# A change to a kernel

A Trainium2 kernel in raw Bass for eight cores. Each change is traced through the code before it is run; then its result is given, and at the end why.

## The inputs

The reference program's inputs, by name, type and shape, before any split over the cores:

~~~text
L0_attn_a_x: float32 [4, 512, 256]
L0_attn_a_qkv_w: float32 [16, 48]
L0_attn_a_conv_w0: float32 [8, 1, 3, 3]
L0_attn_a_conv_b0: float32 [8]
L0_attn_a_conv_w1: float32 [8, 1, 3, 3]
L0_attn_a_conv_b1: float32 [8]
L0_attn_a_proj_w: float32 [16, 16]
L0_attn_a_proj_b: float32 [16]
L0_attn_a_ln_w: float32 [16]
L0_attn_a_ln_b: float32 [16]
L0_attn_b_w_qkv: float32 [768, 256]
L0_attn_b_b_qkv: float32 [768]
L0_ffn_gate_W_packed: int32 [2048, 128]
L0_ffn_gate_scales: float32 [2048, 8]
L0_ffn_up_W_packed: int32 [2048, 128]
L0_ffn_up_scales: float32 [2048, 8]
L0_ffn_down_W_packed: int32 [256, 1024]
L0_ffn_down_scales: float32 [256, 64]
~~~

## The kernel

This version passes the check below. Parts that the changes do not touch are left out, as marked.

~~~python
from contextlib import ExitStack
import numpy as np
import concourse.bass as bass
from concourse import mybir
P = 128
CORES = 8
PAIR = 2
ROWS, D = 512, 256
RT = ROWS // P
OWN = ROWS // PAIR
QT = OWN // P
GRP = 32
OGRP = GRP // PAIR
KT = D // P
CH = 16
HCH = CH // 2
WIN = 8
# ... lines 18 to 23 left out
NH, HD = 16, 16
# ... lines 25 to 28 left out
EPS = 1e-5
# ... lines 30 to 34 left out
MAX_EXP = 8
MQK, MKQ = 2 * P, P // PAIR
# ... lines 37 to 39 left out
C_COS = C_MKQ + MKQ
C_SIN = C_COS + ROWS
C_BOTH = C_SIN + ROWS
# ... lines 43 to 55 left out
constants_set clock_words_set blocks_ready second_blocks_ready conv_bias_ready conv_bias_projected conv_bias_taken
raw_scales_in scale_max_ready scale_max_turned scale_max_spread scale_max_all scale_max_taken
var_ready rstd_ready xn_ready xt_ready xt_evacuated xt_lo_ready
dve_chain pool_chain
# ... lines 60 to 66 stand in the diff
b_qk_projected b_rope_sum b_rope_ready b_hi_ready b_lo_ready b_max_row_in
b_picked b_picked_out b_spilled0 b_spilled1 b_spilled2 b_spilled3 b_stacked0 b_stacked1 b_heads_set
b_v_ready b_v_out b_vhi_ready b_vlo_ready b_qk_ready b_max_taken b_max_scaled b_max_t_ready b_max_hi b_max_lo
b_max_in0 b_max_in1 b_kq_ready b_exp_ready b_phi_ready b_plo_ready b_plo_shared b_av_done
# ... lines 71 to 75 left out
def program(nc, x, x_rows, a_qkv_blocks, a_shifted_blocks, a_proj_blocks, a_taps, a_conv_bias, a_proj_w, a_rows,
            b_qkv_t, b_bias_t, bv_row, ring_rows, head_picks, gate_words, gate_scale_t, up_words,
            up_scale_t, down_words, down_scale_t, consts, scratch, spill, out):
    f32, f16, bf16, i32 = mybir.dt.float32, mybir.dt.float16, mybir.dt.bfloat16, mybir.dt.int32
# ... lines 80 to 82 left out
    AX = mybir.AxisListType
    ctx = ExitStack()
    with ctx:
        def sb(name, shape, dt=f32):
            return ctx.enter_context(nc.sbuf_tensor(name, shape, dt))
# ... lines 88 to 94 left out
        cos_t = con[:, C_COS:C_COS + ROWS]
        sin_t = con[:, C_SIN:C_SIN + ROWS]
        both_parts = con[:, C_BOTH:C_BOTH + OUT]
        masks = sb("masks", [P, P + MQK + MKQ], bf16)
        eye_bf, mask_qk, mask_kq = masks[:, 0:P], masks[:, P:P + MQK], masks[:, P + MQK:P + MQK + MKQ]
# ... lines 100 to 130 left out
        half_neg = sb("half_neg", [P, RT])
        row_memory = sb("row_memory", [P, 4 * RT * D])
        X, xn = (row_memory[:, n * RT * D:(n + 1) * RT * D].rearrange("p (j d) -> p j d", j=RT) for n in range(2))
# ... lines 134 to 145 left out
        def part(shape, dt=f32):
            n = int(np.prod(shape[1:]))
            size = n * mybir.dt.size(dt) // 4
            at = arena_at[0]
            arena_at[0] = at + size
            assert arena_at[0] <= TEMPS_AT + 3 * RT * D
            v = arena[0:shape[0], at:at + size]
            if dt != f32:
                v = v.bitcast(dt)
            names = "abcd"[:len(shape) - 1]
            if len(names) == 1:
                return v
            return v.rearrange(f"p ({' '.join(names)}) -> p {' '.join(names)}",
                               **{k: n for k, n in zip(names, shape[1:])})
# ... lines 160 to 164 left out
            def link(ins):
                count[0] += 1
                ins.then_inc(sem, 1)
                eng.wait_ge(sem, count[0])
            return link
        def ln_gather(dve, link, tiles):
# ... lines 171 to 174 left out
            nc.vector.tensor_scalar(veps[:, here], mv[:, here, 1], EPS, 2.0 ** (-2 * X_EXP), ALU.add, ALU.mult
                                    ).then_inc(s["var_ready"], 1)
        def ln_root(pool, tiles, n=0):
            pool.wait_ge(s["var_ready"], n + 1)
            here = slice(tiles[0], tiles[-1] + 1)
            nc.gpsimd.tensor_tensor(rstd[:, here], veps[:, here], half_neg[:, here], ALU.pow).then_inc(s["rstd_ready"], 1)
        def ln_apply(dve, src, tiles, n=0):
            dve.wait_ge(s["rstd_ready"], n + 1)
            for j in tiles:
                nc.vector.tensor_scalar(xn[:, j, :], src[:, j, :], mv[:, j, 0:1], rstd[:, j:j + 1],
                                        ALU.subtract, ALU.mult).then_inc(s["xn_ready"], 1)
        def keep_clock(o, count):
            for _ in range(count):
                nc.tensor.matmul(o, w_hi[0][:, F - P:F], w_hi[0][:, F - ROWS:F], start=True, stop=True)
# ... lines 189 to 199 left out
        xna = sb("xna", [P, RT, D])
        a_back = xna
        a_stats = sb("a_stats", [P, RT, 6])
        a_mv = sb("a_mv", [P, RT, 2])
        a_veps = sb("a_veps", [P, RT])
        a_rstd = sb("a_rstd", [P, RT])
        score = [sb(f"score{br}", [P, WG, WIN, WIN]) for br in range(2)]
        smx = [sb(f"smx{br}", [P, WG * WIN]) for br in range(2)]
        rsum = [sb(f"rsum{br}", [P, WG, WIN]) for br in range(2)]
# ... lines 209 to 215 stand in the diff
        arena_at[0] = 0
        R = 3
        gl = [part([P, ROWS]) for _ in range(2)]
        inter = [part([P, ROWS]) for _ in range(R)]
        ih = [part([P, ROWS], f16) for _ in range(R)]
        il = [part([P, ROWS], f16) for _ in range(R)]
# ... lines 222 to 224 left out
        prod = [part([P, HCH, WG, WIN * WIN]) for _ in range(2)]
        flat = prod[0].rearrange("p a b c -> p (a b c)")
        att, att2, tok = (flat[:, n * RT * D:(n + 1) * RT * D] for n in range(3))
        codes, scale = zip(*((part([P, F], u8), part([P, F])) for _ in range(3)))
# ... lines 229 to 232 left out
        qkv_rows = part([P, WG, 4, BLK])
        qk_cols = part([P, 2, WG, HCH, WIN])
        v_cols = part([P, WIN, 2, BLK])
        arena_at[0] = TEMPS_AT
        xta = part([P, KT, ROWS])
        xtp = part([P, WIN, HALVES, ROWS // WIN])
        xbr = [part([P, WG, WIN, HCH]) for _ in range(2)]
        arena_at[0] = TEMPS_AT
        brt = part([P, HALVES, ROWS])
# ... lines 242 to 271 left out
        def decode_values(dve, n):
            m, c2 = PIECES[n]
            dve.wait_ge(s["codes_decoded"], n + 1)
            dve.wait_ge(s[f"scales_in{n}"], 16)
            if n >= 2:
                dve.wait_ge(s["weight_lo_ready"], n - 1)
            g = scale[m][:, c2 * PIECE:(c2 + 1) * PIECE].unsqueeze(1).broadcast_to([P, 2, PIECE])
            nc.vector.scalar_tensor_tensor(wf[n % 2][:].rearrange("p (e n) -> p e n", e=2), mag[n % 2][:],
                                           rpow2[:, m:m + 1], g, ALU.mult, ALU.mult
                                           ).then_inc(s["weight_f32_ready"], 1)
# ... lines 282 to 301 left out
        def halve(dve, stage):
            for n in HALVED[stage]:
# ... lines 304 to 306 left out
                nc.vector.tensor_tensor(lower, lower, upper, ALU.add).then_inc(s["a_halved"], 1)
# ... lines 308 to 327 left out
        def add_attention(dve, n):
            dve.wait_ge(s["x_rows_in"], 16)
            dve.wait_ge(s[f"a_back{n}"], 16 * QT)
            for j in range(n * QT, (n + 1) * QT):
                nc.vector.tensor_tensor(X[:, j], X[:, j], a_back[:, j], ALU.add).then_inc(s["x_taken"], 1)
        def prepare():
            with nc.Block() as block:
                @block.sync
                def _(sp):
# ... lines 337 to 342 left out
                    def attn_a(dst, src):
                        sp.dma_start(dst, src).then_inc(s["attn_a_weights_in"], 16)
                    for j in range(RT):
                        sp.dma_start(X[:, j], x[0, j * P:(j + 1) * P]).then_inc(s[f"a_x_in{j}"], 16)
                    sp.dma_start(con[:, 0:C_COS], consts[:, 0:C_COS]).then_inc(s["consts_in"], 16)
# ... lines 348 to 354 left out
                    for m, words in enumerate((gate_words, up_words, down_words)):
                        sp.dma_start(codes[m], words).then_inc(s[f"codes_in{m}"], 16)
                    for n in range(len(PIECES)):
                        load_scale(n)
                    sp.dma_start(con[:, C_COS:], consts[:, C_COS:]).then_inc(s["tables_in"], 16)
                    sp.dma_start(bqk[:].rearrange("p a b c -> p (a b c)"), b_bias_t
                                 ).then_inc(s["attn_b_weights_in"], 16)
                    sp.dma_start(picks[:].rearrange("p n w l m -> p (n w l m)"), head_picks
                                 ).then_inc(s["attn_b_weights_in"], 16)
                    sp.dma_start(bv[:].rearrange("p a b -> p (a b)"), bv_row.unsqueeze(0).broadcast_to([P, NH * HD])
                                 ).then_inc(s["attn_b_weights_in"], 16)
                    sp.wait_ge(s["a_xn_ready"], RT)
                    sp.dma_start(X, x_rows.rearrange("(j p) w -> p j w", p=P)).then_inc(s["x_rows_in"], 16)
                    t4 = tok.rearrange("p (j c w) -> p j c w", j=RT, c=CH)
                    back = scratch.rearrange("c (q w) -> c q w", w=D)
                    for j in range(QT):
                        dst = scratch[:, j * P * CH:(j + 1) * P * CH].rearrange("c (p w) -> p c w", w=CH)
                        sp.wait_ge(s["a_tok_ready"], j + 1)
                        sp.dma_start(dst, t4[:, j]).then_inc(s[f"a_stored{j // QT}"], 16)
                    for o in range(PAIR):
                        sp.wait_ge(s[f"a_stored{o}"], 16 * QT)
                        for t in range(QT):
                            sp.dma_start(a_back[:, QT * o + t],
                                         back[t * CH // QT:(t + 1) * CH // QT, o * OGRP:(o + 1) * OGRP]
                                         ).then_inc(s[f"a_back{o}"], 16)
                    sp.wait_ge(s["x_rows_in"], 16)
                    sp.wait_ge(s["tables_in"], 16)
                    sp.wait_ge(s["attn_b_weights_in"], 16 * 3)
                @block.gpsimd
                def _(pool):
                    nc.gpsimd.memset(half_neg[:], -0.5).then_inc(s["constants_set"], 1)
# ... lines 386 to 388 left out
                    for n in range(2):
                        pool.wait_ge(s["a_var_ready"], n + 1)
                        here = slice(n * QT, (n + 1) * QT)
                        nc.gpsimd.tensor_tensor(a_rstd[:, here], a_veps[:, here], half_neg[:, here], ALU.pow
                                                ).then_inc(s["a_rstd_ready"], 1)
                    pool.wait_ge(s["a_xt_ready"], 1)
                    pool.wait_ge(s["attn_a_weights_in"], 16 * 5)
# ... lines 396 to 407 stand in the diff
                    blocks = a_qkv_blocks.rearrange("p (b w t c) -> p b w t c", b=2, w=3, c=HCH)
                    act.wait_ge(s["a_x_in0"], 16)
                    act.dma_start(shifted[:].rearrange("p a b c -> p (a b c)"), a_shifted_blocks
                                  ).then_inc(s["a_first_weights_in"], 16)
                    act.dma_start(conv[:].rearrange("p a b c -> p (a b c)"),
                                  a_taps.unsqueeze(0).broadcast_to([P, 2 * 3 * HCH])
# ... lines 414 to 451 left out
                    for m in range(2):
                        act.wait_ge(s["a_proj_ready"], m + 1)
                        h = slice(m * RT * D // 2, (m + 1) * RT * D // 2)
                        nc.scalar.activation(att2[:, h], bank(2 + m), ACT.Square).then_inc(s["a_sq_ready"], 1)
                    t4 = tok.rearrange("p (j c w) -> p j c w", j=RT, c=CH)
                    for j in range(QT, RT):
                        act.wait_ge(s["a_tok_ready"], j + 1)
                        act.dma_start(scratch[:, j * P * CH:(j + 1) * P * CH].rearrange("c (p w) -> p c w", w=CH), t4[:, j]
                                      ).then_inc(s[f"a_stored{j // QT}"], 16)
# ... lines 461 to 463 left out
                def _(pe):
# ... lines 465 to 467 left out
                    for j in range(RT):
                        pe.wait_ge(s["a_xn_ready"], j + 1)
# ... lines 470 to 570 left out
                def _(dve):
                    link = chain(dve, s["dve_chain"])
                    nc.vector.memset(w_hi[0][:, F - ROWS:F], 0.0).then_inc(s["clock_words_set"], 1)
                    def taps_of(br, tap):
                        return conv[:, br, tap, :].unsqueeze(1).broadcast_to([P, WIN, HCH])
                    for n in range(2):
                        these = range(n * QT, (n + 1) * QT)
                        for j in these:
                            dve.wait_ge(s[f"a_x_in{j}"], 16)
                            ins = nc.vector.bn_stats(a_stats[:, j, :], X[:, j, :])
                        link(ins)
                        for j in these:
                            ins = nc.vector.bn_aggr(a_mv[:, j, :], a_stats[:, j, :])
                        link(ins)
# ... lines 585 to 590 stand in the diff
                    link(ins)
# ... lines 592 to 603 stand in the diff
                    ins.then_inc(s["second_blocks_ready"], 1)
                    nc.vector.tensor_copy(conv_bias_wide[:], conv_bias[:].broadcast_to([CH, P])
                                          ).then_inc(s["conv_bias_ready"], 1)
                    def scale_max_own():
                        dve.wait_ge(s["scale_max_turned"], 1)
                        link(nc.vector.tensor_reduce(smax_own[:], bank(4)[0:3, 0:P], AX.X, ALU.max))
                        nc.vector.tensor_scalar(smax_diag[:], ident[0:3, 0:3], smax_own[:, 0:1], None, ALU.mult
                                                ).then_inc(s["scale_max_spread"], 1)
                    def take_projected():
                        dve.wait_ge(s["conv_bias_projected"], 1)
                        nc.vector.tensor_tensor(pb_, pb_, bank(5)[:, 0:CH], ALU.add).then_inc(s["conv_bias_taken"], 1)
# ... lines 615 to 617 left out
                    def centre_projection():
                        dve.wait_ge(s["conv_bias_taken"], 1)
                        for rows, w, mean in ((bdp[:], WIN, centre[:]),
                                              (pb_.unsqueeze(1), 1, centre[:, 0:1])):
                            n = rows.shape[0]
                            link(nc.vector.tensor_reduce(mean, rows, AX.X, ALU.add))
                            link(nc.vector.tensor_scalar(mean, mean, -1.0 / CH, None, ALU.mult))
                            link(nc.vector.tensor_tensor(rows, rows, mean.unsqueeze(2).broadcast_to([n, w, CH]), ALU.add))
                        link(nc.vector.tensor_tensor(pb_w[:], pb_, lw, ALU.mult))
                        nc.vector.tensor_tensor(bdp_w[:], bdp[:], lw.unsqueeze(1).broadcast_to([P, WIN, CH]), ALU.mult)
                        for wide_, row in ((pb_wide[:], pb_), (pb_wide_w, pb_w[:])):
                            ins = nc.vector.tensor_copy(wide_.rearrange("p (t c) -> p t c", c=CH),
                                                        row.unsqueeze(1).broadcast_to([P, ROWS // CH, CH]))
                        ins.then_inc(s["pb_wide_ready"], 1)
                    def scale_powers():
                        dve.wait_ge(s["scale_max_taken"], 1)
                        link(nc.vector.tensor_scalar(pow2[:].bitcast(i32), gmax[:].bitcast(i32), 0x7F800000, None,
                                                     ALU.bitwise_and))
                        link(nc.vector.reciprocal(rpow2[:], pow2[:]))
                        link(nc.vector.tensor_scalar(rpow2[:], rpow2[:], 2.0 ** (W_EXP + 14), None, ALU.mult))
                    def softmax(br):
                        s64 = score[br][:].rearrange("p g i j -> p (g i) j")
                        S = bank(br).rearrange("p (w j) -> p w j", j=WIN)
                        dve.wait_ge(s["a_summed"], 4 * (br + 1))
                        link(nc.vector.tensor_reduce(smx[br][:], S, AX.X, ALU.max))
                        nc.vector.tensor_tensor(s64, S, smx[br][:].unsqueeze(2).broadcast_to([P, WG * WIN, WIN]),
                                                ALU.subtract).then_inc(s["a_score_shifted"], 1)
# ... lines 645 to 672 left out
                    link(nc.vector.tensor_copy(masks[:], con[:, C_ID:C_ID + P + MQK + MKQ]))
                    back = 2.0 ** -(X_EXP + W_EXP)
                    link(nc.vector.tensor_scalar(c_ge[:], pow2[:, 0:1], back, None, ALU.mult))
                    link(nc.vector.tensor_scalar(c_in[:], rpow2[:, 0:1], 2.0 ** (I_EXP - X_EXP - 2 * W_EXP - 14), None,
                                                 ALU.mult))
                    link(nc.vector.tensor_tensor(c_dn[:], pow2[:, 0:1], pow2[:, 1:2], ALU.mult))
                    link(nc.vector.tensor_scalar(c_dn[:], c_dn[:], pow2[:, 2:3], 2.0 ** -(W_EXP + I_EXP),
                                                 ALU.mult, ALU.mult))
                    dve.wait_ge(s["attn_b_weights_in"], 16 * 3)
                    link(nc.vector.tensor_scalar(bqk[:], bqk[:], 2.0 ** (X_EXP + WB_EXP), None, ALU.mult))
                    TH = RT * CH // 2
                    full = [P, TH, CH]
                    def half_of(t, m):
                        return t[:, m * RT * D // 2:(m + 1) * RT * D // 2].rearrange("p (t c) -> p t c", c=CH)
# ... lines 687 to 692 left out
                    ins.then_inc(s["a_second_t_out"], 1)
                    decode_values(dve, 0)
                    decode_codes(dve, link, 1)
# ... lines 696 to 710 stand in the diff
                            nc.vector.tensor_tensor(
                                tok.rearrange("p (j c w) -> p j w c", j=RT, c=CH)[:, j],
# ... lines 713 to 718 stand in the diff
                    decode_values(dve, 2)
                    weight_lo(dve, 2)
                    add_attention(dve, 0)
            nc.all_engine_barrier(sems_to_clear=stage_signals)
# ... lines 723 to 726 left out
        def feed_forward(last):
            rows = OWN if last else ROWS
            tiles = rows // P
            parts = [range(tiles)] if last else [range(QT), range(QT, RT)]
            G = ROWS // rows
# ... lines 732 to 735 left out
            with nc.Block() as block:
                @block.sync
                def _(sp):
                    if not last:
                        sp.dma_start(wb32, b_qkv_t.rearrange("(k p) w n -> p k (w n)", p=P)
                                     ).then_inc(s["b_weights_f32_in"], 16)
                        sp.wait_ge(s["b_weights_f32_in"], 16)
                    if last:
                        sp.wait_ge(s["f_done"], tiles)
                        sp.dma_start(out.rearrange("(j p) w -> p j w", p=P), xn[:, 0:tiles]
                                     ).then_inc(s["x_out_stored"], 16)
                        sp.wait_ge(s["x_out_stored"], 16)
                @block.gpsimd
                def _(pool):
# ... lines 750 to 752 left out
                def _(act):
# ... lines 754 to 784 left out
                def _(pe):
                    transpose_rows(pe, lambda r, kt: r.rearrange("p (m k) -> p k m", k=KT)[:, kt],
                                   4 if last else 9, parts)
                    def hidden(m, i, o, part=None):
                        cols = slice(0, rows) if part is None else slice(part[0] * P, (part[-1] + 1) * P)
                        for g in range(G):
                            n = 0
                            for w, xx, ready in ((w_hi[m], xh, "xt_evacuated"), (w_lo[m], xh, None),
                                                 (w_hi[m], xl, "xt_lo_ready")):
                                for kt in range(KT):
                                    if i == m == g == 0 and ready:
                                        pe.wait_ge(s[ready], KT * parts.index(part) + kt + 1)
# ... lines 797 to 845 left out
                def _(dve):
# ... lines 847 to 858 left out
                    for n, these in enumerate(parts):
                        cols = slice(these[0] * P, (these[-1] + 1) * P)
                        for kt in range(KT):
                            dve.wait_ge(s["xt_evacuated"], KT * n + kt + 1)
                            nc.vector.tensor_tensor(xl[:, kt, cols], turned_bank(n, kt)[:, cols], xh[:, kt, cols],
                                                    ALU.subtract).then_inc(s["xt_lo_ready"], 1)
                    def inter_lo(i):
# ... lines 866 to 868 left out
                        nc.vector.tensor_tensor(il[i % R], inter[i % R], ih[i % R], ALU.subtract
                                                ).then_inc(s["inter_lo_ready"], 1)
                    for i in range(NST):
                        if not last and i in LATE_AT:
                            decode_codes(dve, link, LATE_AT[i])
                            decode_values(dve, LATE_AT[i])
# ... lines 875 to 878 left out
                        if not last and 0 <= i - 1 - WB_AT < WB_PIECES:
                            n = i - 1 - WB_AT
                            dve.wait_ge(s["wb_hi_ready"], n + 1)
                            nc.vector.scalar_tensor_tensor(wb_piece(wb_parts[1], n), wb_piece(wb32, n), 2.0 ** WB_EXP,
                                                           wb_piece(wb_parts[0], n), ALU.mult, ALU.subtract
# ... lines 884 to 888 left out
                        nc.vector.scalar_tensor_tensor(inter[i % R], gl[i % 2], c_in[:, 0:1],
                                                       up_bank(i), ALU.mult, ALU.mult
                                                       ).then_inc(s["inter_ready"], 1)
                    inter_lo(NST - 1)
                    for j in range(tiles):
                        dve.wait_ge(s["down_finished"], j // per_bank + 1)
                        nc.vector.scalar_tensor_tensor((xn if last else X)[:, j], down_tile(j), c_dn[:, 0:1], X[:, j],
                                                       ALU.mult, ALU.add).then_inc(s["f_done"], 1)
                        if not last and j:
                            dve.wait_ge(s["f_done"], j)
                            nc.vector.bn_stats(stats[:, j - 1, :], X[:, j - 1, :])
                    if not last:
                        dve.wait_ge(s["f_done"], RT)
# ... lines 902 to 909 stand in the diff
        rh = part([P, 4, ROWS], f16)
        rl = part([P, 4, ROWS], f16)
        def turn_bank(t, swap):
# ... lines 913 to 915 left out
        def wide(which):
            return ROWS if which else OWN
# ... lines 918 to 923 left out
        vf = part([P, RT, NH, HD])
        pt = [part([P, STRIPS]) for _ in range(PR)]
        ph = [part([P, STRIPS], f16) for _ in range(PR)]
        pl = [part([P, STRIPS], f16) for _ in range(PR)]
        ot = [row_memory[:, 2 * RT * D + n * ROWS:2 * RT * D + (n + 1) * ROWS] for n in range(2)]
        nmax = sb("nmax", [P, NH * QT])
        mxh = sb("mxh", [2 * QT, 2, 2, P], f16)
        rec = sb("rec", [P, QT, NH // 2])
        osc = sb("osc", [P, QT, NH // 2, HD])
# ... lines 933 to 944 left out
        def out_bank(h):
            return bank(2 + h)[:, 0:QT * NH // 4 * OUT]
        def column_bank():
            return bank(4, 2)
        def attention_b():
# ... lines 950 to 956 stand in the diff
                        rows = slice(HD * first % P, P)
                        for lo, src, ready in ((0, rh, "b_hi_ready"), (1, rl, "b_lo_ready")):
                            sp.wait_ge(s[ready], t + 1)
                            sp.dma_start(spill[which, first:HG * (g + 1), lo, :, 0:wide(which)],
                                         src[rows, t, 0:wide(which)]).then_inc(s[f"b_spilled{t}"], 16)
                    def stack(t):
                        g, which = turn_of(t)
                        heads = slice((PICKED, HG)[g], HG * (g + 1))
                        sp.wait_ge(s[f"b_spilled{t}"], 32)
                        stacked = s[f"b_stacked{g}"]
                        both = spill[which, heads, :, :, 0:wide(which)].rearrange("n l c r -> (l c) n r")
                        dst = (qs, ks)[which]
                        sp.dma_start(dst[0:2 * HD, heads, :], both).then_inc(stacked, 16)
                        if which:
                            sp.dma_start(dst[2 * HD:4 * HD, heads, :], both).then_inc(stacked, 16)
                        else:
                            for c, lo in ((2, 1), (3, 0)):
                                sp.dma_start(dst[HD * c:HD * c + HD, heads, :],
                                             spill[which, heads, lo, :, 0:wide(which)].rearrange("n c r -> c n r")
# ... lines 976 to 980 left out
                    def max_row(q):
                        max_in = s[f"b_max_in{q % 2}"]
                        if q >= 2:
# ... lines 984 to 990 stand in the diff
                    max_row(1)
                    spill_out(3)
                    stack(2)
# ... lines 994 to 997 left out
                def _(pool):
# ... lines 999 to 1003 left out
                    for t in range(4):
                        if t == 2:
                            pool.wait_ge(s["b_vhi_ready"], 1)
                            nc.gpsimd.tensor_tensor(va[:, :, :, HD:2 * HD], vf, va[:, :, :, 0:HD], ALU.subtract
# ... lines 1008 to 1010 left out
                        nc.gpsimd.tensor_tensor(rl[:, t, 0:w], qf[:, t, 0:w], rh[:, t, 0:w], ALU.subtract
                                                ).then_inc(s["b_lo_ready"], 1)
                    for n in range(NH):
# ... lines 1014 to 1016 left out
                        mine = slice(0, STRIPS // 2 if n >= NH - SHARED else STRIPS)
                        nc.gpsimd.tensor_tensor(pl[n % PR][:, mine], pt[n % PR][:, mine], ph[n % PR][:, mine], ALU.subtract
                                                ).then_inc(s["b_plo_ready"], 1)
                @block.scalar
                def _(act):
# ... lines 1022 to 1044 left out
                    def probabilities(n):
# ... lines 1046 to 1048 left out
                        nc.scalar.activation(pt[n % PR], column_bank()[:, 0:STRIPS], ACT.Exp,
                                             scale=float(HD) ** -0.5).then_inc(s["b_exp_ready"], 1)
# ... lines 1051 to 1055 left out
                    def weighted_out(p):
# ... lines 1057 to 1059 left out
                        nc.scalar.copy(ot[p % 2][:, 0:OWN], bank(6 + p % 2)[:, 0:OWN]).then_inc(s["b_o_out"], 1)
# ... lines 1061 to 1077 left out
                def _(pe):
# ... lines 1079 to 1103 left out
                    for k, (which, n) in enumerate(PICK_ORDER):
                        pe.wait_ge(s["b_rope_sum"], 4 if which and n >= 2 else 2)
                        w = wide(which)
                        for m in range(1 if which else 2):
                            for lo, (src, ready) in enumerate(((rh, "b_hi_ready"), (rl, "b_lo_ready"))):
                                pe.wait_ge(s[ready], 1 if which else 2)
                                ins = nc.tensor.matmul(pick_bank(which, n)[0:4 * HD, m * w:(m + 1) * w],
                                                       picks[:, n + m, which, lo, :], src[:, 1 - which, 0:w],
                                                       start=lo == 0, stop=lo == 1)
                        ins.then_inc(s["b_picked"], 1)
                    def row_scores(n):
# ... lines 1115 to 1119 left out
                            pe.wait_ge(s["b_stacked1"], 16 * 5)
                        S = bank(score_base(n), ring)
                        for k, (t, (o, w)) in enumerate(QK_STRIP.items()):
                            if n >= 1 and (n >= LEAD or n % 2 == 0 or n == 3):
# ... lines 1124 to 1130 stand in the diff
                                             ).then_inc(s["b_qk_ready"], 1)
                    def max_turn(q):
                        pe.wait_ge(s["b_max_scaled"], q + 1)
                        if q >= 3:
                            pe.wait_ge(s["b_max_lo"], q)
                        nc.tensor.transpose(max_bank(q)[0:2 * QT, 0:P],
                                            nmax[:, 2 * QT * q:2 * QT * (q + 1)], ident
                                            ).then_inc(s["b_max_t_ready"], 1)
                    def column_scores(n):
                        if n:
                            pe.wait_ge(s["b_exp_ready"], n)
                        S = column_bank()
                        if n in FILLED:
                            keep_clock(S[:, 0:ROWS], FILLED[n])
# ... lines 1145 to 1152 stand in the diff
                        ins.then_inc(s["b_kq_ready"], 1)
                    def values(n):
                        p, r = divmod(n, 2)
# ... lines 1156 to 1162 left out
                        for t in range(RT):
                            o, w = KQ_STRIP[t]
                            for x, part_ in enumerate((ph, pl)):
                                ins = nc.tensor.matmul(bank(6 + p % 2)[OW * r:OW * r + OW, t * MKQ:OWN],
# ... lines 1167 to 1170 left out
                    def turn(p):
                        pe.wait_ge(s["b_o_out"], p + 1)
                        for j in range(QT):
                            o = (j * NH // 4 + p % (NH // 4)) * OUT
                            ins = nc.tensor.matmul(out_bank(p // (NH // 4))[:, o:o + OUT],
# ... lines 1176 to 1181 stand in the diff
                    project(2, (0,))
                    max_turn(0)
# ... lines 1184 to 1190 stand in the diff
                    column_scores(1)
                    max_turn(1)
                    for n in range(steps):
# ... lines 1194 to 1211 left out
                def _(dve):
                    link = chain(dve, s["dve_chain"])
                    ln_gather(dve, link, range(RT))
                    ln_apply(dve, X, range(RT))
                    for kt in range(KT):
                        dve.wait_ge(s["xt_evacuated"], kt + 1)
                        nc.vector.tensor_tensor(in_order(xl[:, kt, :]), by_core(bank(6 + kt)),
                                                in_order(xh[:, kt, :]), ALU.subtract
                                                ).then_inc(s["xt_lo_ready"], 1)
                    def rope(t):
                        g, which = turn_of(t)
                        w = wide(which)
                        for swap, (dst, table) in enumerate(((qf, cos_t), (rsin, sin_t))):
# ... lines 1225 to 1229 left out
                            nc.vector.scalar_tensor_tensor(o, src, bqk[:, which, swap, g:g + 1], tab,
                                                           ALU.add, ALU.mult).then_inc(s["b_rope_sum"], 1)
# ... lines 1232 to 1245 left out
                    def maxima(n):
                        for k, (t, (o, w)) in enumerate(QK_STRIP.items()):
                            dve.wait_ge(s["b_qk_ready"], QT * n + k + 1)
# ... lines 1249 to 1251 left out
                        if n % 2:
                            m = nmax[:, QT * (n - 1):QT * (n + 1)]
                            dve.wait_ge(s["b_max_taken"], QT * (n + 1))
                            nc.vector.tensor_scalar(m, m, 2.0 ** -MAX_EXP, None, ALU.mult
                                                    ).then_inc(s["b_max_scaled"], 1)
                    def max_lo(q):
# ... lines 1258 to 1260 left out
                        nc.vector.tensor_tensor(mxh[:, q % 2, 1, :], max_bank(q)[0:2 * QT, 0:P],
                                                mxh[:, q % 2, 0, :], ALU.subtract).then_inc(s["b_max_lo"], 1)
# ... lines 1263 to 1284 left out
                    for n in range(NH - SHARED, NH):
# ... lines 1286 to 1288 left out
                        nc.vector.tensor_tensor(pl[n % PR][:, mine], pt[n % PR][:, mine], ph[n % PR][:, mine],
                                                ALU.subtract).then_inc(s["b_plo_shared"], 1)
# ... lines 1291 to 1322 left out
def head_picks():
    picks = np.zeros((P, PICKED, 2, 2, 4, HD), np.float16)
    d = np.arange(HD)
    for n in range(PICKED):
        for which, order in enumerate(((0, 1, 1, 0), (0, 1, 0, 1))):
            for c, lo in enumerate(order):
                picks[HD * n + d, n, which, lo, c, d] = 1
    return picks.reshape(P, -1)
def kernel(**inputs):
    import concourse.bacc as bacc
    from concourse.bass_utils import run_bass_kernel_spmd
    given = {n: np.asarray(v) for n, v in inputs.items()}
    a, f = "L0_attn_a_", "L0_ffn_"
    arrays = {"x": np.ascontiguousarray(given[a + "x"])}
    w, pw = given[a + "qkv_w"], given[a + "proj_w"]
    blocks = np.zeros((WIN, CH, 2, 3, WIN, HCH), w.dtype)
    shifted = np.zeros((WIN, CH, 3, WIN, HCH), w.dtype)
    proj = np.zeros((2, WIN, HCH, WIN, CH), pw.dtype)
# ... lines 1341 to 1348 left out
    arrays["a_qkv_blocks"] = columns.reshape(P, -1)
    arrays["a_shifted_blocks"] = shifted.reshape(P, -1)
    arrays["a_proj_blocks"] = proj.reshape(P, -1)
    arrays["a_taps"] = np.stack([given[a + "conv_w0"][:, 0, 1, :].T, given[a + "conv_w1"][:, 0, :, 1].T]).reshape(-1)
    arrays["a_conv_bias"] = np.concatenate([given[a + "conv_b0"], given[a + "conv_b1"]]).reshape(CH, 1)
    arrays["a_proj_w"] = np.ascontiguousarray(pw)
    arrays["a_rows"] = np.concatenate([given[a + n] for n in ("proj_b", "ln_w", "ln_b")])
    w = given["L0_attn_b_w_qkv"].reshape(NH, 3, HD, D).transpose(3, 1, 0, 2).reshape(D, 3, NH * HD)
    bias = given["L0_attn_b_b_qkv"].reshape(2, HG, 3, HD)
    swapped = np.arange(NH * HD).reshape(NH, 2, HD // 2)[:, ::-1].reshape(-1)
    arrays["b_qkv_t"] = np.ascontiguousarray(
        np.stack([w[:, 0], w[:, 0][:, swapped], w[:, 1], w[:, 1][:, swapped], w[:, 2]], 1))
# ... lines 1361 to 1367 stand in the diff
    def by_pair(t, rows):
        return t.T.reshape(NCH // 2, rows, D).swapaxes(0, 1).reshape(rows, F)
    def low_bytes(t):
        t = np.ascontiguousarray(t.reshape(P, QUARTERS, 2, PIECE // 2).swapaxes(2, 3)).reshape(P, F)
        return np.ascontiguousarray(t.view(np.uint8).reshape(P, F, t.dtype.itemsize)[:, :, 0])
    for n in MATRICES:
        w, sc = given[f + n + "_W_packed"], given[f + n + "_scales"]
        w, sc = (by_pair(w, P), by_pair(sc, D // QB)) if n == "down" else (by_chunk(w), by_chunk(sc))
        arrays[n + "_words"], arrays[n + "_scale_t"] = low_bytes(w), np.ascontiguousarray(sc)
    x = arrays.pop("x")
    per_core = []
    for core in range(CORES):
        b, half = divmod(core, PAIR)
        place = (np.arange(GRP) + OGRP * half) % GRP
        grouped = x[b].reshape(CH, GRP, D)[:, place]
        per_core.append({
            "x": np.ascontiguousarray(x[b].reshape(GRP, CH, D)[place]).reshape(1, ROWS, D),
            "x_rows": np.ascontiguousarray(grouped.reshape(CH, PAIR, OGRP, D).transpose(1, 0, 2, 3)).reshape(ROWS, D),
            **arrays,
# ... lines 1387 to 1390 left out
    scratch = nc.dram_tensor("scratch", (CH, ROWS * CH), mybir.dt.float32, kind="Internal").ap()
    spill = nc.dram_tensor("spill", (2, NH, 2, HD, ROWS), mybir.dt.float16, kind="Internal").ap()
    out = nc.dram_tensor("out_dram", (OWN, D), mybir.dt.float32, kind="ExternalOutput").ap()
# ... lines 1394 to 1397 left out
    return np.stack([np.concatenate(own[PAIR * b:PAIR * b + PAIR], 1).reshape(ROWS, D)
                     for b in range(CORES // PAIR)])
~~~

## The check

Each version is built for the chip and then run in the instruction-level simulator with its race detector on. The run must end, and the outputs must be finite and agree with the reference within bounds. A version can fail by a data race, a semaphore race, a deadlock, NaN or inf, wrong values, a read of memory that it has not written, or a refusal by the build. The simulator fills memory that was never written with NaN and refuses most reads of bytes that still belong to an earlier tile. The race detector takes semaphore waits and drains, with what follows from them, as order. Queue order serves between TensorE's matmuls and transposes, except in the row-tile case below; on another engine it does not order a compute instruction's write after an earlier compute instruction's read, whatever the distance. It also counts as data races, when nothing orders them, two engines on one PSUM bank and 32-partition quadrant, reads included; two matmuls from different row tiles of one tiling mode into one bank and quadrant; and two Pool instructions in which different Q7 cores both read or both write the same 16 partitions, the cores being counted from each operand's start partition. A wait on an engine's compute instruction covers its earlier compute instructions. Most reads of SBUF or PSUM bytes last written under another tensor's name are refused, padding included.

## Change 1, to the kernel above

~~~diff
--- before.py
+++ after.py
@@ -60,7 +60,7 @@
 a_x_in0 a_x_in1 a_x_in2 a_x_in3 a_var_ready a_rstd_ready a_xn_ready a_xt_ready a_xt_out a_xt_placed
 a_qkv_ready a_qkv_out a_conv_ready a_v_out a_product a_halved a_summed a_score_shifted a_exp_ready a_prob_ready a_xn_biased
 a_branch_ready a_branch_t_ready a_branch_t_out a_second_t_out pb_wide_ready a_proj_ready a_weighted_ready
-a_sq_ready a_att_var a_att_rstd a_tok_ready a_stored0 a_stored1
+a_sq_ready a_att_var a_tok_ready a_stored0 a_stored1
 gate_ready up_ready gelu_table_asked gelu_ready inter_ready inter_hi_ready inter_lo_ready
 down_used down_finished f_done
 b_weights_f32_in wb_hi_ready wb_lo_ready
@@ -209,7 +209,7 @@
         pb_wide_w = score[1][:].rearrange("p g i j -> p (g i j)")
         pb_w = sb("pb_w", [P, CH])
         centre = sb("centre", [P, WIN])
-        v16, r16 = (sb(name, [P, RT * CH]) for name in ("v16", "r16"))
+        v16, r16, t16 = (sb(name, [P, RT * CH]) for name in ("v16", "r16", "t16"))
         raw_scales = score[0][:].rearrange("p a b c -> p (a b c)")[:, 0:3 * P].rearrange("p (m n) -> p m n", m=3)
         mag = [sb(f"mag{n}", [P, 2, PIECE], f16) for n in range(2)]
         wf = [sb(f"wf{n}", [P, 2 * PIECE]) for n in range(2)]
@@ -396,12 +396,6 @@
                     xt3 = xna[:].rearrange("p j (t c) -> p (j t) c", c=CH)
                     nc.gpsimd.tensor_tensor(xt3, xt3, lb.unsqueeze(1).broadcast_to([P, RT * CH, CH]), ALU.add
                                             ).then_inc(s["a_xn_biased"], 1)
-                    TH = RT * CH // 2
-                    for m in range(2):
-                        h = slice(m * TH, (m + 1) * TH)
-                        pool.wait_ge(s["a_att_var"], m + 1)
-                        nc.gpsimd.tensor_tensor(r16[:, h], v16[:, h], half_neg[:, 0:1].broadcast_to([P, TH]), ALU.pow
-                                                ).then_inc(s["a_att_rstd"], 1)
                 @block.scalar
                 def _(act):
                     scale_a = float(HCH) ** -0.5
@@ -585,6 +579,12 @@
                         here = slice(n * QT, (n + 1) * QT)
                         nc.vector.tensor_scalar(a_veps[:, here], a_mv[:, here, 1], EPS, None, ALU.add
                                                 ).then_inc(s["a_var_ready"], 1)
+                    for j in range(RT):
+                        if j % QT == 0:
+                            dve.wait_ge(s["a_rstd_ready"], j // QT + 1)
+                        nc.vector.tensor_scalar(xna[:, j, :], X[:, j, :], a_mv[:, j, 0:1],
+                                                a_rstd[:, j:j + 1], ALU.subtract, ALU.mult
+                                                ).then_inc(s["a_xn_ready"], 1)
                     dve.wait_ge(s["a_first_weights_in"], 16 * 3)
                     for tap in range(3):
                         ins = nc.vector.tensor_tensor(shifted[:, tap], shifted[:, tap], taps_of(0, tap), ALU.mult)
@@ -592,12 +592,6 @@
                     link(nc.vector.tensor_tensor(bd1[:, 3], shifted[:, 0], shifted[:, 1], ALU.add))
                     nc.vector.tensor_tensor(bd1[:, 3], bd1[:, 3], shifted[:, 2], ALU.add
                                             ).then_inc(s["blocks_ready"], 1)
-                    for j in range(RT):
-                        if j % QT == 0:
-                            dve.wait_ge(s["a_rstd_ready"], j // QT + 1)
-                        nc.vector.tensor_scalar(xna[:, j, :], X[:, j, :], a_mv[:, j, 0:1],
-                                                a_rstd[:, j:j + 1], ALU.subtract, ALU.mult
-                                                ).then_inc(s["a_xn_ready"], 1)
                     dve.wait_ge(s["attn_a_weights_in"], 16 * 5)
                     for tap in range(3):
                         ins = nc.vector.tensor_tensor(bd2[:, 5 - tap], bd2[:, 2], taps_of(1, tap), ALU.mult)
@@ -696,15 +690,19 @@
                     for m in range(2):
                         h = slice(m * TH, (m + 1) * TH)
                         dve.wait_ge(s["a_sq_ready"], m + 1)
-                        link(nc.vector.tensor_reduce(v16[:, h], half_of(att2, m), AX.X, ALU.add))
-                        nc.vector.tensor_scalar(v16[:, h], v16[:, h], 1.0 / CH, EPS, ALU.mult, ALU.add
-                                                ).then_inc(s["a_att_var"], 1)
-                    decode_values(dve, 1)
+                        nc.vector.tensor_reduce(v16[:, h], half_of(att2, m), AX.X, ALU.add).then_inc(s["a_att_var"], 1)
+                    dve.wait_ge(s["a_att_var"], 2)
+                    link(nc.vector.tensor_scalar(v16[:], v16[:], 1.0 / CH, EPS, ALU.mult, ALU.add))
+                    link(nc.vector.tensor_scalar(r16[:].bitcast(i32), v16[:].bitcast(i32), -0.5, float(0x5F3759DF),
+                                                 ALU.mult, ALU.add))
+                    for _ in range(3):
+                        link(nc.vector.scalar_tensor_tensor(t16[:], r16[:], -0.5, r16[:], ALU.mult, ALU.mult))
+                        link(nc.vector.tensor_tensor(t16[:], t16[:], v16[:], ALU.mult))
+                        link(nc.vector.scalar_tensor_tensor(r16[:], t16[:], 1.5, r16[:], ALU.add, ALU.mult))
                     dve.wait_ge(s["a_xn_biased"], 1)
                     for m in range(2):
                         h = slice(m * TH, (m + 1) * TH)
                         dve.wait_ge(s["a_weighted_ready"], m + 1)
-                        dve.wait_ge(s["a_att_rstd"], m + 1)
                         link(nc.vector.tensor_tensor(half_of(att, m), bank(m).rearrange("p (t c) -> p t c", c=CH),
                                                      r16[:, h].unsqueeze(2).broadcast_to(full), ALU.mult))
                         for j in range(m * RT // 2, (m + 1) * RT // 2):
@@ -713,6 +711,7 @@
                                 att.rearrange("p (j w c) -> p j w c", j=RT, c=CH)[:, j],
                                 xna[:, j, :].rearrange("p (w c) -> p w c", c=CH), ALU.add
                             ).then_inc(s["a_tok_ready"], 1)
+                    decode_values(dve, 1)
                     weight_lo(dve, 0)
                     weight_lo(dve, 1)
                     decode_codes(dve, link, 2)
@@ -902,8 +901,8 @@
                         link(nc.vector.bn_stats(stats[:, RT - 1, :], X[:, RT - 1, :]))
             nc.all_engine_barrier(sems_to_clear=stage_signals)
         arena_at[0] = 0
-        qs = part([66, NH, OWN], f16)
-        ks = part([66, NH, ROWS], f16)
+        qs = part([67, NH, OWN], f16)
+        ks = part([67, NH, ROWS], f16)
         va = part([P, RT, NH, OW], f16)
         qf = part([P, 4, ROWS])
         rsin = part([P, 4, ROWS])
@@ -950,7 +949,8 @@
             with nc.Block() as block:
                 @block.sync
                 def _(sp):
-                    sp.dma_start(ks[64:66], ring_rows).then_inc(s["b_max_row_in"], 16)
+                    sp.dma_start(ks[64:67], ring_rows[0:3]).then_inc(s["b_max_row_in"], 16)
+                    sp.dma_start(qs[64:65], ring_rows[3:4, :, 0:OWN]).then_inc(s["b_max_row_in"], 16)
                     def spill_out(t):
                         g, which = turn_of(t)
                         first = (PICKED, HG)[g]
@@ -984,7 +984,7 @@
                             sp.wait_ge(max_in, 32 * (q // 2))
                         for lo in range(2):
                             sp.wait_ge(s["b_max_lo"] if lo else s["b_max_hi"], q + 1)
-                            sp.dma_start(qs[64 + lo:65 + lo, 2 * q:2 * q + 2, :].rearrange(
+                            sp.dma_start(qs[65 + lo:66 + lo, 2 * q:2 * q + 2, :].rearrange(
                                 "o n (t r) -> o (n t) r", r=P), mxh[:, q % 2, lo, :]).then_inc(max_in, 16)
                     max_row(0)
                     spill_out(2)
@@ -1124,7 +1124,7 @@
                                 pe.wait_ge(s["b_max_taken"], QT * (n - 1 if n >= LEAD else n - 2) + k + 1)
                             if o >= 512 and n >= LEAD:
                                 pe.wait_ge(s["b_max_lo"], n // 2)
-                            nc.tensor.matmul(S[:, o:o + w], qs[0:64, n, t * P:(t + 1) * P], ks[0:64, n, 0:w],
+                            nc.tensor.matmul(S[:, o:o + w], qs[0:65, n, t * P:(t + 1) * P], ks[0:65, n, 0:w],
                                              start=True, stop=False, skip_group_check=True)
                             nc.tensor.matmul(S[:, o + w - MQK:o + w], eye_bf, mask_qk,
                                              start=False, stop=True, skip_group_check=True
@@ -1145,8 +1145,8 @@
                         if n % 2 == 0:
                             pe.wait_ge(s[f"b_max_in{n // 2 % 2}"], 32 * (n // 4 + 1))
                         for t, (o, w) in KQ_STRIP.items():
-                            nc.tensor.matmul(S[:, o:o + w], ks[0:66, n, t * P:(t + 1) * P],
-                                             qs[0:66, n, t * MKQ:OWN], start=True, stop=False,
+                            nc.tensor.matmul(S[:, o:o + w], ks[0:67, n, t * P:(t + 1) * P],
+                                             qs[0:67, n, t * MKQ:OWN], start=True, stop=False,
                                              skip_group_check=True)
                             ins = nc.tensor.matmul(S[:, o:o + MKQ], eye_bf, mask_kq,
                                                    start=False, stop=True, skip_group_check=True)
@@ -1176,6 +1176,7 @@
                                                    ot[p % 2][:, j * P:(j + 1) * P], both_parts,
                                                    start=True, stop=True)
                         ins.then_inc(s["b_o_t_ready"], 1)
+                    pe.wait_ge(s["b_max_row_in"], 32)
                     row_scores(0)
                     row_scores(1)
                     pe.wait_ge(s["b_v_out"], 1)
@@ -1184,7 +1185,6 @@
                     project(2, (1,))
                     row_scores(2)
                     row_scores(3)
-                    pe.wait_ge(s["b_max_row_in"], 16)
                     column_scores(0)
                     pe.wait_ge(s["b_rope_sum"], 6)
                     project(3)
@@ -1361,7 +1361,8 @@
     both = np.stack([bias[:, :, 0:2], np.roll(bias[:, :, 0:2], HD // 2, -1)])
     arrays["b_bias_t"] = np.ascontiguousarray(both.transpose(2, 4, 3, 0, 1)).reshape(P, 8)
     arrays["bv_row"] = np.ascontiguousarray(bias[:, :, 2]).reshape(-1)
-    arrays["ring_rows"] = np.full((2, NH, ROWS), 2.0 ** MAX_EXP, np.float16)
+    arrays["ring_rows"] = np.full((4, NH, ROWS), 2.0 ** MAX_EXP, np.float16)
+    arrays["ring_rows"][3] = 0
     arrays["head_picks"] = head_picks()
     def by_chunk(t):
         return t.T.reshape(-1, NCH // 2, P, 2).swapaxes(2, 3).reshape(-1, F)
~~~

### Trace

1. The hunks, in order:
   - Signals: `a_att_rstd` goes.
   - `t16` joins `v16`, `r16`, each [128, 64] f32.
   - Pool: two `ALU.pow` instructions go, with their `a_att_var` waits and `a_att_rstd` increments.
   - DVE: the `xna` loop (waits `a_rstd_ready`, increments `a_xn_ready`) moves above the `shifted`/`bd1` work.
   - DVE: the reciprocal square root becomes an integer guess and three Newton rounds on `t16`, `r16`. `decode_values(dve, 1)` moves after the token loop.
   - `qs` and `ks` get 67 partitions. Two DMAs fill `ks[64:67]` and `qs[64:65]` under `b_max_row_in`. Max rows go to `qs[65 + lo]`.
   - Row scores use K=65, column scores K=67. The PE wait becomes 32 and moves before `row_scores(0)`.
   - Host: `ring_rows` becomes (4, 16, 512), row 3 zero.

2. Removed Pool block. It waited on `a_att_var` 1 and 2 and fed DVE's `a_att_rstd` waits. Both ends leave in the diff, so no printed wait lacks a producer. `a_xn_biased` is still incremented above it. `half_neg` remains for the two earlier uses.

3. Moved `xna` loop. At j=0 it needs `a_rstd_ready` 1, at j=2 it needs 2. Pool supplies these after `a_var_ready` 1 and 2, which DVE incremented just above. Can Pool depend on work now placed later? Its printed lines before that are the `half_neg` memset and lines 386 to 388, which are left out; the printed part has no such dependence. `a_mv` is linked after `bn_aggr`; `X` was covered by `a_x_in0..3`, waited on by DVE itself. The `x_rows` DMA overwrites `X` only after `a_xn_ready` reaches 4, which implies all four reads finished. `a_back` shares `xna`, but its DMA follows stored tokens. The tap work needs `a_first_weights_in` 48, and the ACT DMA printed waits only for `a_x_in0`, so the swap adds no cycle there.

4. Variance. For m=0 and m=1 the reduces write disjoint 32-column halves of `v16` and each increments `a_att_var`. `dve.wait_ge(s["a_att_var"], 2)` requires both, so the whole-tile `tensor_scalar` reads finished data. The signal has no other printed increments, and 2 is reached in one way. `att2` is guarded by `a_sq_ready` m+1.

5. Is the bit trick legal and accurate? Integer operands are converted to fp32 and an immediate is fp32, as the Trainium skill states for VectorE. For v=1e-5 the bits are about 925353388; times -0.5 plus 1597463007 gives about 1134786313, inside int32. For v=1 it gives about 1064800000. Rounding at 2^30 costs steps of 64 to 128, which is tiny beside the guess's own 3.4% error. The variance is a mean of squares plus EPS, so it is positive. Output to i32 through a bitcast keeps the four-byte size.

6. Newton round: t = (r·-0.5)·r, t = t·v, r = (t+1.5)·r. That is r(1.5 - 0.5vr²). Errors run about 3.4e-2, 1.8e-3, 5e-6, then fp32 rounding. Each instruction is linked, so `t16` is written before its first read and `r16` is complete before the multiply by `bank(m)`. Replacing the `a_att_rstd` wait is closed by the last `link` of round three.

7. `decode_values(dve, 1)` now follows the token loop. Could a consumer of `weight_f32_ready` 2 block the tokens? Formerly DVE reached it only after both `a_sq_ready` waits, so ACT could not wait for it before the two Square activations. After those, ACT's printed lines go directly to the token stores; only lines 461 to 463 follow. A weight split there comes after the stores, whose `a_tok_ready` values 3 and 4 no longer need piece 1. No printed PE wait concerns `weight_f32_ready`. `mag[1]` was written by `decode_codes(dve, link, 1)`; `decode_codes` 2 comes later, as before. `weight_lo(dve, 1)` still follows `decode_values` 1. The cycle does not form on printed lines.

8. Space. `t16` adds 256 bytes per partition. `part` sizes from `shape[1:]`, so 66 to 67 rows adds none. The full total cannot be formed.

9. New rows. `ks[64:67]` takes rows 0..2, each 256 = 2**MAX_EXP. `qs[64:65]` takes row 3, zero, over 16 heads and 256 columns. Row scores with `0:65` add 0·256 = 0 to the old sum. Column scores over 67 rows add 0·256 + 256·hi + 256·lo, with hi at partition 65 and lo at 66. This equals the old 66-row product. Declared DRAM shapes stand in left-out lines; the host array has the required four rows.

10. Does the early `qs[64:65]` DMA hit live arena bytes? `qs` covers words 0..2047, `ks` 2048..6143. In the earlier layout, words 0..1023 are `gl` and 1024..2559 `inter`, scratch of `feed_forward`'s loop, in which the `wb_parts` pieces are made. Hence `wb_parts` cannot sit under `qs`. The `all_engine_barrier` printed before the new layout orders the old readers.

11. First reads. The two DMAs each add 16 to `b_max_row_in`. A semaphore shared by two DMAs in flight together is unsafe for partial counts, but 32 is the full sum, so it shows both landed. PE waits for 32 before `row_scores(0)`; the later removed wait for 16 is covered by PE program order. SP issues both before any wait, so no deadlock arises.

12. Do row-score reads overlap max-row writes? The read covers partitions 0..64, the writes hit 65 and 66. For heads 2q and 2q+1 the column reads of 65 and 66 still wait on `b_max_in`: n=0 asks 32 on slot 0, n=2 asks 32 on slot 1, n=14 asks 128 on slot 1, matching four q per slot at 32 each. No moved index leaves partition 64 unwritten, and 66 is written for lo before that wait passes.

13. Operand rules. K=65 and K=67 start at partition 0 with both operands equal, up to 128 rows. K=65 no longer fits 64 rows, so it spans the array like the K=128 mask matmul into the same bank; this brings the two row tilings together rather than apart. fp16 operands are unchanged.

14. Weighing: no fault follows from the printed lines. The riskiest new access is the row-score read of `qs[64]` and `ks[64]`, closed by `pe.wait_ge(s["b_max_row_in"], 32)`. Next is the delayed `decode_values` 1, closed by ACT's printed order of Squares then stores. The forecast is a pass, with residual doubt in the omitted ACT, Pool and weight lines.

Verdict before the run: it passes the check (chance of passing: 84 in 100).

### Result

The version passed the check. It also gave the right result on a Trainium2 chip.

## Why change 1 passed

A near version deadlocked:

~~~text
DeadlockException: Deadlock detected!
simulate(): machine quiescent with 8 timeline(s) still parked — deadlock:
  Core 0: ACT waits for DVE, DVE waits for ACT.
  Core 0: ACT is stuck at I-163 (Activation, kernel.py:292): weight_f32_ready (Sem215) is 1 and must be >= 2. DVE I-692 (TensorScalarPtr, kernel.py:279) would add 1, but comes 8 instructions after I-678, where DVE is stuck; 9 more instructions would add to it.
  Core 0: DVE is stuck at I-678 (TensorTensor, kernel.py:295): weight_hi_ready (Sem216) is 1 and must be >= 2. ACT I-163 (Activation, kernel.py:292) would add 1, but ACT is stuck at it; 10 more instructions would add to it.
[cut]
~~~

From that version to this one:

~~~diff
--- before.py
+++ after.py
@@ -712,4 +712,5 @@
                                 xna[:, j, :].rearrange("p (w c) -> p w c", c=CH), ALU.add
                             ).then_inc(s["a_tok_ready"], 1)
+                    decode_values(dve, 1)
                     weight_lo(dve, 0)
                     weight_lo(dve, 1)
~~~

The place that breaks most easily is `decode_values(dve, 1)`, which moves from before the token loop to after it. It adds to `weight_f32_ready`. ACT waits for that count before it adds to `weight_hi_ready`, and DVE's `weight_lo(dve, 1)` needs the latter.

The one line that keeps this right is `decode_values(dve, 1)` standing ahead of `weight_lo(dve, 1)`.

The near version differs by that line alone, and its message shows the ring. ACT at I-163 finds `weight_f32_ready` at 1 and needs 2. DVE at I-678, a TensorTensor, finds `weight_hi_ready` at 1 and needs 2. The next DVE add, I-692, comes 8 instructions after I-678. It is likely the add of `decode_values(dve, 2)`, which the code issues after `weight_lo(dve, 1)`. So neither side can move.

With the line present, the second add precedes I-678's wait in DVE's program, ACT's wait is met, and `weight_hi_ready` can reach 2.

The rule comes from the message and the code: an engine must issue the increment its partner needs before it waits for something that the partner can give only after receiving that increment. Moving the call past the token loop keeps that order. The simulator passed this version, and a Trainium2 chip gave the right result separately.

The trace in hindsight. The forecast was right. 

Step 7 decided it: it kept `decode_values` 1 before `weight_lo(dve, 1)` and asked whether the later call could hold up the tokens. It did not spell out the ring that dropping the call would make. The weight split on ACT and the body of `weight_lo` are left out, so step 7 rested there on printed order and names; the near version's message supplies the two waits. Step 3 rested partly on left-out Pool lines.

The run settles those doubts for this version, and also the `ring_rows` shape left open in step 9 and the space total left open in step 8. The chip's right result speaks for the integer guess of step 5 there.

To carry over. When a call that feeds another engine is moved later on its own queue, check that it still comes before the first wait on that queue which the other engine can satisfy only after receiving that call's increment.
